# A change to a kernel

A Trainium2 kernel in raw Bass. Each change is traced through the code before it is run; then its result is given, and at the end why.

## The inputs

From the reference program:

~~~python
kernel_name = 'mk_adaln_d1_jaxref_r8_e04ca5'
~~~

The reference program's inputs, by name, type and shape:

~~~text
L0_attn_x: float32 [8, 256, 256]
L0_attn_qkv_w: float32 [768, 256]
L0_attn_proj_w: float32 [256, 256]
L0_attn_proj_b: float32 [256]
L0_ffn_gate_w: float32 [16, 256]
L0_ffn_w1: bfloat16 [16, 176, 256]
L0_ffn_w2: bfloat16 [16, 256, 176]
L0_ffn_w3: bfloat16 [16, 176, 256]
L0_ffn_sw1: bfloat16 [352, 256]
L0_ffn_sw2: bfloat16 [256, 352]
L0_ffn_sw3: bfloat16 [352, 256]
L0_c: float32 [8, 256]
L0_wmod: float32 [256, 1536]
~~~

## The kernel

This version passes the check below. Parts that the changes do not touch are left out, as marked.

~~~python
from contextlib import ExitStack
import concourse.bass as bass
import numpy as np
from concourse import mybir
F32 = mybir.dt.float32
I32 = mybir.dt.int32
BF16 = mybir.dt.bfloat16
ALU = mybir.AluOpType
ACT = mybir.ActivationFunctionType
AX = mybir.AxisListType
B, N, D = 8, 256, 256
T = B * N
P = 128
C = D // P
TT = T // P
U = N // P
HEADS, HD, WIN = 32, 8, 8
QB = 16
KB = 2 * QB
GH = 8
OC = GH * HD
G = D // OC
BL = P // QB
# ... lines 24 to 26 left out
E, I, SI, TOPK = 16, 176, 352, 2
IH = I // 2
SK = -(-SI // P)
PARTS = 3
PB = 32 * PARTS
NS = (T * TOPK + E * (P - 1)) // P
RING = 4
GT = 4
GROUPS = TT // GT
STAGE = E * SI
EXACT = 3
ROUND = (0, TT - 3 * U, TT)
ROUNDS = len(ROUND) - 1
MOST = max(z - a for a, z in zip(ROUND, ROUND[1:]))
WARM = 30
ZEROED = B
PIECE = 1024
# ... lines 44 to 53 stand in the diff
BCW = P + U * BL * QB + 2 * P
def build(nc, x, wqkvT, projT, proj_b, cT, wmod, gateT, w13T, w2T, sw13T, sw2T, cf, cb, out):
    ctx = ExitStack()
    with ctx:
        def sb(name, shape, dt=F32):
            return ctx.enter_context(nc.sbuf_tensor(name, shape, dt))
        def sem(name):
            return ctx.enter_context(nc.semaphore(name))
        class Region:
            def __init__(self, tensor):
                self.tensor, self.at = tensor, 0
            def take(self, pattern, shape, dt=F32):
                n = int(np.prod([v for v in shape])) * (2 if dt == BF16 else 4) // 4
                v = self.tensor[:, self.at:self.at + n]
                self.at += n
                assert self.at <= self.tensor.shape[1]
                if dt != F32:
                    v = v.bitcast(dt)
                if len(shape) == 1:
                    return v
                names = pattern.split()
                return v.rearrange(f"p ({pattern}) -> p {pattern}", **dict(zip(names[1:], shape[1:])))
# ... lines 76 to 80 left out
        late = Region(second_region)
        last = Region(second_region)
        xT_region = sb("xT_region", [P, C * T])
        xT = xT_region[:, :].rearrange("p (c t) -> p c t", c=C)
        early = Region(xT_region)
        early.at = C * T - 11 * D
        xs = sb("xs", [P, TT, D])
        cft = sb("cft", [P, FCW])
# ... lines 89 to 101 left out
        gbb = sb("gbb", [P, B, D])
# ... lines 103 to 110 left out
        xn = attn.take("u d", (U, D,))
        hT = attn.take("c n", (C, N,))
        region = sb("region", [P, 12288])
        at = C * GH * N
        qbd = region[:, 0:at].rearrange("p (c h n) -> p c h n", c=C, h=GH)
        kT = attn.take("c n", (C, PADN,))
        qT = attn.take("c n", (C, N,))
        vS = attn.take("u d", (U, D,))
        S = region[:, at:at + 2048].rearrange("p (u g q) -> p u g q", u=U, g=GH)
        PT = region[:, at + 2048:at + 4096].rearrange("p (u g q) -> p u g q", u=U, g=GH)
        vbd = region[:, at + 4096:at + 8192].rearrange("p (b o f) -> p b o f", o=G, f=OC)
        vbd_h = region[:, at + 4096:at + 8192].rearrange("p (b m h) -> p b m h", m=KB, h=GH)
        mx = sb("mx", [P, U, NBLK])
        rsum = attn.take("u c t", (U, C, P,))
        w13_late = region[:, 0:STAGE // 2].bitcast(BF16)
        w13 = [v.rearrange("p (e i) -> p e i", e=E) for v in (staged, w13_late)]
        yk = region[:, 0:TOPK * TT * D].rearrange("p (k t d) -> p k t d", k=TOPK, t=TT)
        w2 = sb("w2", [IH, 2, E, D])
# ... lines 129 to 137 stand in the diff
        cand = sb("cand", [P, MOST, E])
        oh = sb("oh", [P, TOPK, TT, E])
        ohb = sb("ohb", [P, TT + 1, E], BF16)
        top = sb("top", [P, TOPK, TT])
        rtop = sb("rtop", [P, TOPK, TT])
        gatew = sb("gatew", [P, TOPK, TT])
        den = sb("den", [P, TT])
        have = sb("have", [P, E])
        tiles_of = sb("tiles_of", [P, ROUNDS + 1, E])
        behind = sb("behind", [P, ROUNDS + 1, E])
# ... lines 148 to 184 stand in the diff
        addmask = cbt[:, P:P + U * BL * QB].rearrange("p (u x q) -> p u x q", u=U, q=2 * QB)
        bank = [ctx.enter_context(nc.psum_tensor(f"bank{i}", [P, 1024], F32)) for i in range(4)]
        SP = [bank[0], bank[1]]
        SPV = [SP[u][:, :].rearrange("p (x h y t) -> p x h y t", x=BL // 2, h=GH, y=2) for u in range(U)]
        ZP = [bank[2][:, u * 512:u * 512 + D].rearrange("p (c t) -> p c t", c=C) for u in range(U)]
        SM = [SP[u][:, 0:D].rearrange("p (c t) -> p c t", c=C) for u in range(U)]
        M0 = bank[3][:, 0:512]
        M1 = bank[3][:, 512:1024]
        M = [M0, M1]
        MB = [M[u][:, 0:C * P].rearrange("p (c t) -> p c t", c=C) for u in range(U)]
        LG = M1[:, C * P:C * P + U * E].rearrange("p (u e) -> p u e", u=U)
        def pair(n):
            return bank[(n + (n >= SK * AHEAD)) % 2]
        def SA(n):
            return pair(n)[:, 0:GT * P]
        def SB(n):
            return pair(n)[:, 512:512 + GT * P]
        def UP(s):
            return bank[0][:, (s % 2) * 512:(s % 2) * 512 + 2 * I]
        def RTP(s):
            return bank[1][:, (s % 2) * 512:(s % 2) * 512 + C * P]
        def HT(s):
            return bank[2][0:IH, (s % 2) * 512:(s % 2) * 512 + 2 * P].rearrange("p (k t) -> p k t", t=P)
# ... lines 208 to 217 stand in the diff
            "st", "mv", "ve", "rs", "xn", "mu", "h"))
        xT_p, xT_s, lg_p, lg_s = (sem(n) for n in ("xT_p", "xT_s", "lg_p", "lg_s"))
        ld_g, ld_sw, ld_ew, ld_late = (sem(n) for n in ("ld_g", "ld_sw", "ld_ew", "ld_late"))
        su_p, su_s, su_m, sy_p, sy_s, sh_s = (sem("s" + n) for n in ("u_p", "u_s", "u_m", "y_p", "y_s", "h_s"))
        rt, ohb_s, rank_p, rank_s, pos_s, gate_s, row_w = (sem(n) for n in (
            "rt", "ohb_s", "rank_p", "rank_s", "pos_s", "gate_s", "row_w"))
# ... lines 224 to 230 stand in the diff
        hi_s, less_s, mid_s, lo_s = (sem("part_" + n) for n in ("hi", "less", "mid", "lo"))
        fetch = [sem(f"fetch{k}") for k in range(RING)]
        put = [sem(f"put{k}") for k in range(RING)]
        ld_y = [sem(f"ld_y{k}") for k in range(B)]
        f_a, f_b, f_c, f_d, f_e = (sem("f_" + n) for n in "abcde")
        ld_c, ld_cf, ld_qkv, ld_cb, ld_wp = (sem("ld_" + n) for n in ("c", "cf", "qkv", "cb", "wp"))
        warm_s = sem("warm_s")
        ld_x = [sem(f"ld_x{k}") for k in range(B)]
        ld_wm = [sem(f"ld_wm{k}") for k in range(3)]
        mod_c = sem("mod_c")
        c_exp, c_den, c_inv, c_silu = (sem("c_" + n) for n in ("exp", "den", "inv", "silu"))
        mod_p, mod_r, g_sgn, g_abs, g_fin, modT_p, modT_s, mod_st, mod_ld, ld_gb = (sem(n) for n in (
            "mod_p", "mod_r", "g_sgn", "g_abs", "g_fin", "modT_p", "modT_s", "mod_st", "mod_ld", "ld_gb"))
        pads, v_z, q_e, v_w, v_e, pb_s = (sem(n) for n in ("pads", "v_z", "q_e", "v_w", "v_e", "pb_s"))
        ln_st, ln_mv, ln_ve, ln_rs, ln_xn = (sem("ln_" + n) for n in ("st", "mv", "ve", "rs", "xn"))
        hT_p, hT_s, q_p, q_s, k_p, k_s, v_p, v_s = (sem(n) for n in (
            "hT_p", "hT_s", "q_p", "q_s", "k_p", "k_s", "v_p", "v_s"))
        s_p, s_m, s_t, s_mx, s_sub = (sem("s_" + n) for n in ("p", "m", "t", "mx", "sub"))
        pt_p, pt_s, sm_p, z_p, z_r, o_s, pr_p, ga_s, x1_s = (sem(n) for n in (
            "pt_p", "pt_s", "sm_p", "z_p", "z_r", "o_s", "pr_p", "ga_s", "x1_s"))
        st_out = sem("st_out")
        block = ctx.enter_context(nc.Block())
        def wait(eng, s, v):
            if not (isinstance(v, int) and v <= 0):
                eng.wait_ge(s, v)
# ... lines 256 to 260 left out
        def _(sp):
            sp.dma_start(cts[:, :, :], cT.rearrange("(c p) b -> p c b", p=P)).then_inc(ld_c, 16)
            wmod_t = wmod.rearrange("(c p) n -> p c n", p=P)
            def load_wmod(k):
                sp.dma_start(wms[:, :, k * 512:(k + 1) * 512], wmod_t[:, :, k * 512:(k + 1) * 512]).then_inc(ld_wm[k], 16)
            def load_x(b):
                sp.dma_start(xs[:, U * b:U * b + U, :], x_t[:, U * b:U * b + U, :]).then_inc(ld_x[b], 16)
# ... lines 268 to 272 left out
            sp.wait_ge(pads, 4)
            for k in range(2):
                for r in (0, WIN + N):
                    sp.dma_start(vd[k, r:r + WIN], vbd[0:WIN, 0].rearrange("p o f -> p (o f)")).then_inc(v_z, 16)
            def spread_q(b):
                wait(sp, q_s, b + 1)
                wait(sp, s_p, U * b)
                for h in range(GH // 2 if b == 0 else GH):
                    sp.dma_start(qbd[h:P:GH, :, h, :], qT[h:P:GH, :, :]).then_inc(q_e, 16)
            def values_out(b):
                wait(sp, v_s, b + 1)
                wait(sp, v_e, 16 * G * (b - 1))
                sp.dma_start(vd[b % 2, WIN:WIN + N].rearrange("(u p) d -> p u d", p=P), vS[:, :, :]).then_inc(v_w, 16)
            def values_in(b):
                wait(sp, v_w, 16 * (b + 1))
                wait(sp, z_p, U * b)
                for o in range(G):
                    rows = vd[b % 2, :, OC * o:OC * (o + 1)]
                    sp.dma_start(vbd[KB * o:KB * (o + 1), :, o, :],
                                 bass.AP(rows.tensor, rows.offset, [[D, KB], [QB * D, N // QB], [1, OC]])).then_inc(v_e, 16)
            def modulation(b):
                wait(sp, l2_h, b - 1)
                wait(sp, mod_ld, 16 * b)
                sp.dma_start(modb[:, b % 2, :], moddram[b, 2 * D:5 * D].partition_broadcast(P)).then_inc(mod_ld, 16)
            spread_q(0)
            sp.wait_ge(v_z, 16 * 4)
            values_out(0)
            sp.wait_ge(g_fin, 1)
            sp.dma_start(moddram, modrow[:, :]).then_inc(mod_st, 16)
            values_in(0)
            load_x(2)
            sp.wait_ge(mod_st, 16)
# ... lines 305 to 312 left out
                if b + 1 < B:
                    modulation(b + 1)
                    values_in(b + 1)
            sp.dma_start(gbb[:, :, :], bass.AP(moddram.tensor, moddram.offset + 5 * D,
                                               [[0, P], [6 * D, B], [1, D]])).then_inc(ld_gb, 16)
# ... lines 318 to 336 stand in the diff
                sp.dma_start(out_t[b], xs[:, U * b:U * b + U, :]).then_inc(st_out, 16)
            sp.wait_ge(st_out, 16 * B)
        @block.gpsimd
        def _(gp):
            gp.memset(pb[:, :], 0.0).then_inc(pads, 1)
            gp.memset(kT[:, :, :], 0.0).then_inc(pads, 1)
            gp.wait_ge(c_silu, 1)
            gp.memset(qbd, 0.0).then_inc(pads, 1)
# ... lines 345 to 351 stand in the diff
            gp.memset(behind[:, 0], 0.0)
            gp.memset(apart[:, 4], 0.0).then_inc(pads, 1)
            gp.wait_ge(ld_cf, 16)
            def rstd1(b):
                wait(gp, ln_ve, b + 1)
                gp.tensor_tensor(rstd[:, :], ve[:, :], nhalf, ALU.pow).then_inc(ln_rs, 1)
            def rstd2(b):
                wait(gp, l2_ve, b + 1)
                gp.tensor_tensor(rstd2s[:, :], ve2[:, :], nhalf, ALU.pow).then_inc(l2_rs, 1)
            def modulated(b):
                wait(gp, l2_xn, b + 1)
# ... lines 363 to 368 stand in the diff
                gp.tensor_tensor(hx[:, U * b:U * b + U, :], h2[:, :, :],
                                 modb[:, b % 2, D:2 * D].unsqueeze(1).to_broadcast([P, U, D]), ALU.add).then_inc(l2_h, 1)
            def place_rows(r, i):
                if i == 0:
                    gp.wait_ge(pos_s, r + 1)
# ... lines 374 to 380 stand in the diff
                if after > 1:
                    rstd1(it + 2)
                if not first:
                    modulated(it - 1)
                if after == 0:
# ... lines 386 to 392 stand in the diff
            rstd2(B - 1)
            for i in range(FIRST, TOPK * ROUND[1]):
                place_rows(0, i)
# ... lines 396 to 403 stand in the diff
                                      oob_is_err=False).then_inc(put[s % RING], 16)
            for s in range(NS):
                give(s)
        @block.scalar
        def _(act):
            act.dma_start(cft[:, :], cf).then_inc(ld_cf, 16)
# ... lines 410 to 414 left out
            act.wait_ge(pads, 1)
# ... lines 416 to 426 left out
            def keep_q(b):
                wait(act, q_p, b + 1)
                wait(act, q_e, 16 * GH * b)
                act.activation(qT[:, :, :].rearrange("p c n -> p (c n)"), M1, ACT.Copy).then_inc(q_s, 1)
            def keep_k(b):
                wait(act, k_p, b + 1)
                if b == 0:
                    act.wait_ge(pads, 2)
                wait(act, s_p, U * b)
                act.activation(kT[:, :, WIN:WIN + N], M0.rearrange("p (c n) -> p c n", c=C), ACT.Copy).then_inc(k_s, 1)
            def keep_v(b):
                wait(act, v_p, b + 1)
                wait(act, v_w, 16 * b)
                act.activation(vS[:, :, :].rearrange("p u d -> p (u d)"), M1, ACT.Copy).then_inc(v_s, 1)
            def turned_h(b):
# ... lines 442 to 444 left out
                for u in range(U):
                    t = U * b + u
                    last = act.activation(xT[:, :, t * P:(t + 1) * P], MB[u], ACT.Copy)
# ... lines 448 to 450 left out
                act.activation(score[:, U * b:U * b + U, :], LG, ACT.Exp, scale=-1.0).then_inc(lg_s, 1)
            def exponent(it, u):
                n = U * it + u
                wait(act, pt_p, n + 1)
                wait(act, z_p, n - U + 1)
# ... lines 456 to 462 stand in the diff
                n = STAGE // 2
                act.dma_start(staged[:, k * n:(k + 1) * n], w13T[:, k * n:(k + 1) * n]).then_inc(ld_ew, 16)
            def piece(i):
                if i < C:
                    act.wait_ge(ld_sw, 32)
                    last = act.activation(sw13[:, i], sw13_came[:, i], ACT.Copy)
                elif i == C:
                    last = act.activation(sw2[:, :, :].rearrange("p f d -> p (f d)"), sw2_came, ACT.Copy)
                else:
                    k, j = divmod(i - C - 1, E * D // PIECE)
                    act.wait_ge(ld_w2[k], 16)
                    at = slice(j * PIECE, (j + 1) * PIECE)
                    if k == 1:
                        act.wait_ge(wide_s, C + 1 + E * D // PIECE)
                    last = act.activation(w2[:, k].rearrange("p e d -> p (e d)")[:, at], w2_came[k][:, at], ACT.Copy)
                last.then_inc(wide_s, 1)
# ... lines 479 to 504 left out
            act.wait_ge(pads, 7)
# ... lines 506 to 511 left out
            act.wait_ge(pads, 4)
# ... lines 513 to 518 left out
            def silu_g(n):
                p = SI - (SK - 1) * P if n % SK == SK - 1 else P
                wait(act, su_p, n + 1)
                wait(act, su_m, n - 1)
                act.activation(act_g[0:p, n % 2, :], SA(n)[0:p], ACT.Silu).then_inc(su_s, 1)
            silu_g(0)
            turned_h(B - 1)
            silu_g(1)
            gate_exp(B - 1)
            silu_g(2)
            act.wait_ge(z_p, TT)
# ... lines 530 to 535 stand in the diff
                act.activation(act_s[:, s % 2, :], UP(s)[:, 0:I], ACT.Silu).then_inc(silu_s, 1)
            def high(s):
                wait(act, rT_p, s + 1)
                wait(act, up_p, s - 1)
                act.activation(parts[:, s % 2, 0], RTP(s), ACT.Copy).then_inc(hi_s, 1)
            def middle(s):
                wait(act, less_s, s + 1)
                act.activation(parts[:, s % 2, 1], rest[:, s % 2], ACT.Copy).then_inc(mid_s, 1)
            def result(s):
                wait(act, y_p, s + 1)
                wait(act, put[s % RING], 16 * (s // RING))
                act.activation(yo[:, s % RING, :], YP(s), ACT.Copy).then_inc(yo_s, 1)
# ... lines 548 to 556 left out
            for s in range(NS):
# ... lines 558 to 567 left out
            def scaled_y(b):
                act.wait_ge(ld_y[b], 16 * TOPK)
# ... lines 570 to 582 left out
        def _(dve):
            def stats(xt, k):
# ... lines 585 to 592 left out
                dve.tensor_scalar(ve[:, :], mv[:, :, 1], EPS, None, ALU.add).then_inc(ln_ve, 1)
# ... lines 594 to 606 left out
            dve.tensor_scalar(csig[:, :, :], csig[:, :, :], 1.0, None, ALU.add).then_inc(c_den, 1)
# ... lines 608 to 610 left out
            dve.tensor_tensor(cts[:, :, :], cts[:, :, :], csig[:, :, :], ALU.mult).then_inc(c_silu, 1)
            dve.wait_ge(mod_p, 1)
            dve.tensor_copy(modrow[:, 0:D], bank[0][0:B, 0:D])
            dve.tensor_scalar(modrow[:, D:2 * D], bank[0][0:B, D:2 * D], 1.0, None, ALU.add).then_inc(mod_c, 1)
# ... lines 615 to 621 left out
            dve.tensor_copy(modrow[:, 5 * D:6 * D], bank[1][0:B, D:2 * D]).then_inc(mod_r, 1)
# ... lines 623 to 637 left out
            def by_window(it, u):
# ... lines 639 to 641 left out
                dve.tensor_tensor(S[:, u].rearrange("p g (m t) -> p (g m) t", t=QB),
                                  SP[u][:, :].rearrange("p (m t) -> p m t", t=QB),
                                  window.unsqueeze(1).to_broadcast([P, BL * GH, QB]), ALU.mult).then_inc(s_m, 1)
# ... lines 645 to 650 left out
            def less_maximum(it, u):
# ... lines 652 to 654 left out
                dve.tensor_reduce(mx[:, u], sv, AX.X, ALU.max).then_inc(s_mx, 1)
                wait(dve, s_mx, n + 1)
                dve.tensor_tensor(S[:, u].rearrange("p g (k j) -> p (g k) j", j=KB), sv,
                                  mx[:, u, :].unsqueeze(2).to_broadcast([P, NBLK, KB]), ALU.subtract).then_inc(s_sub, 1)
            def over_sum(it, u):
# ... lines 660 to 665 left out
                dve.tensor_tensor(OT[:, u], ZP[u], rsum[:, u], ALU.mult).then_inc(o_s, 1)
            def residual(it, u):
# ... lines 668 to 670 left out
                dve.tensor_tensor(ao[:, u], SP[u][:, 512:512 + D], modb[:, it % 2, 0:D], ALU.mult).then_inc(ga_s, 1)
                wait(dve, ga_s, n + 1)
                dve.tensor_tensor(xs[:, n, :], xs[:, n, :], ao[:, u], ALU.add).then_inc(x1_s, 1)
            def ln2_stats(it):
# ... lines 675 to 683 left out
                dve.tensor_scalar(ve2[:, :], mv2[:, :, 1], EPS, None, ALU.add).then_inc(l2_ve, 1)
# ... lines 685 to 692 left out
            def link(ins):
                links[0] += 1
                ins.then_inc(rt, 1)
                dve.wait_ge(rt, links[0])
# ... lines 697 to 713 left out
            def chosen(r):
                a, z = ROUND[r], ROUND[r + 1]
                dve.tensor_tensor(ohb[:, a:z, :], oh[:, 0, a:z], oh[:, 1, a:z], ALU.add).then_inc(ohb_s, 1)
            def ranked(r):
# ... lines 718 to 720 left out
                link(dve.tensor_tensor(score[:, a:z], ranks[:, 0:n * E].rearrange("p (t e) -> p t e", e=E),
                                       have[:, :].unsqueeze(1).to_broadcast([P, n, E]), ALU.add))
                dve.tensor_tensor(have[:, :], have[:, :], ranks[:, n * E:(n + 1) * E], ALU.add).then_inc(rank_s, 1)
                dve.wait_ge(rank_s, r + 1)
            new, shift, diff, keep, last_shift = (apart[:, q] for q in range(5))
            def new_tiles(r):
                link(dve.tensor_scalar(cnti[:, :], have[:, :], float(P - 1), None, ALU.add))
                link(dve.tensor_scalar(cnti[:, :], cnti[:, :], P.bit_length() - 1, None, ALU.arith_shift_right))
                link(dve.tensor_copy(tiles_of[:, r + 1], cnti[:, :]))
                link(dve.tensor_tensor(new, tiles_of[:, r + 1], tiles_of[:, r], ALU.subtract))
                link(dve.tensor_tensor_scan(behind[:, r + 1], one, new, behind[:, r, E - 1:E], ALU.mult, ALU.add))
                link(dve.tensor_tensor(shift, behind[:, r + 1], tiles_of[:, r + 1], ALU.subtract))
                link(dve.tensor_tensor(diff, last_shift, shift, ALU.subtract))
            def placed(r):
                a, z = ROUND[r], ROUND[r + 1]
                n = [P, z - a, E]
                rank, near = score[:, a:z], cand[:, 0:z - a]
                link(dve.scalar_tensor_tensor(near, rank, 1.0 / P,
                                              tiles_of[:, r].unsqueeze(1).to_broadcast(n), ALU.mult, ALU.is_lt))
                link(dve.tensor_tensor(near, near, diff.unsqueeze(1).to_broadcast(n), ALU.mult))
                link(dve.tensor_tensor(near, near, shift.unsqueeze(1).to_broadcast(n), ALU.add))
# ... lines 742 to 747 stand in the diff
                link(dve.scalar_tensor_tensor(keep, new, 0.0, diff, ALU.is_gt, ALU.mult))
                link(dve.tensor_tensor(last_shift, last_shift, keep, ALU.subtract))
            def main(it, first, after):
                if after == 0:
                    ranked(0)
# ... lines 753 to 778 left out
                if after:
                    by_window(it + 1, 0)
                    turn_s(it + 1, 0)
                residual(it, 1)
            def modulated(b):
# ... lines 784 to 789 stand in the diff
                dve.tensor_tensor(hx[:, U * b:U * b + U, :], h2[:, :, :],
                                  modb[:, b % 2, D:2 * D].unsqueeze(1).to_broadcast([P, U, D]), ALU.add).then_inc(l2_h, 1)
            dve.wait_ge(ld_pb, 16 * PARTS)
            dve.tensor_copy(pb3[:, :], pb[:, :]).then_inc(pb_s, 1)
            for k in range(1, PARTS):
                dve.wait_ge(pb_s, 2 * k - 1)
                for q in range(k, PARTS):
                    a = slice(32 * q, 32 * q + 32)
# ... lines 798 to 800 left out
                for q in range(k, PARTS):
                    a = slice(32 * q, 32 * q + 32)
                    last = dve.tensor_copy(pb3[a, :], pb[a, :])
                last.then_inc(pb_s, 1)
            by_window(0, 0)
            turn_s(0, 0)
            over(main)
# ... lines 808 to 887 stand in the diff
                wait(dve, lo_s, s - 1)
                dve.tensor_tensor(rest[:, s % 2], RTP(s), parts[:, s % 2, 0], ALU.subtract).then_inc(less_s, 1)
            def low(s):
                wait(dve, mid_s, s + 1)
                dve.tensor_tensor(parts[:, s % 2, 2], rest[:, s % 2], parts[:, s % 2, 1], ALU.subtract).then_inc(lo_s, 1)
            def hidden(s):
                wait(dve, silu_s, s + 1)
                wait(dve, ht_p, s - 1)
                dve.tensor_tensor(hid[:, s % 2, :], act_s[:, s % 2, :], UP(s)[:, I:2 * I], ALU.mult).then_inc(hid_s, 1)
            def turned_hidden(s):
                wait(dve, ht_p, s + 1)
                wait(dve, y_p, s - 1)
                dve.tensor_copy(hT2[0:IH, s % 2], HT(s)).then_inc(ht_s, 1)
            less_high(0)
            less_high(1)
            low(0)
            low(1)
            less_high(2)
            hidden(0)
# ... lines 907 to 912 stand in the diff
                    low(s + 3)
                if s + 2 < NS:
# ... lines 915 to 920 stand in the diff
                    k = U * b + u
                    last = dve.scalar_tensor_tensor(yk[:, 0, k], yk[:, 1, k], gatew[:, 1, k:k + 1], yk[:, 0, k],
                                                    ALU.mult, ALU.add)
                last.then_inc(f_b, 1)
            def with_shared(t):
                dve.wait_ge(f_b, t // U + 1)
                dve.wait_ge(sy_p, t + 1)
                dve.tensor_tensor(yk[:, 0, t], YP(t), yk[:, 0, t], ALU.add).then_inc(sy_s, 1)
# ... lines 929 to 935 stand in the diff
                dve.wait_ge(f_c, b + 1)
                dve.wait_ge(sh_s, min(U * b + U, GT * AHEAD))
                v = xs[:, U * b:U * b + U, :]
                dve.tensor_tensor(v, v, yk[:, 0, U * b:U * b + U, :], ALU.add).then_inc(f_d, 1)
            times_b(6)
            times_b(7)
            times_b(8)
            for k in range(RING):
                dve.wait_ge(put[k], 16 * len(range(k, NS, RING)))
            times_b(9)
            combine(0)
            times_b(10)
            combine(1)
            modulated_y(0)
            times_b(11)
# ... lines 951 to 980 left out
        def _(pe):
# ... lines 982 to 1104 left out
            def up_shared(n):
                g, f = divmod(n, SK)
                p = SI - (SK - 1) * P if f == SK - 1 else P
                wait(pe, su_m, n - 1)
# ... lines 1109 to 1112 left out
                last.then_inc(su_p, 1)
            def count(r):
                pe.wait_ge(ohb_s, r + 1)
                pe.wait_ge(k_s, B)
                a, z = ROUND[r], ROUND[r + 1]
                n = z - a
                pe.matmul(ranks[:, 0:n * E], before, ohb[:, a:z, :].rearrange("p t e -> p (t e)"),
                          start=True, stop=False, skip_group_check=True)
                for t in range(n):
                    last = pe.matmul(ranks[:, (t + 1) * E:(n + 1) * E].rearrange("p (t e) -> p t e", e=E), onesb,
                                     ohb[:, a + t, :].unsqueeze(1).to_broadcast([P, n - t, E]), start=False,
                                     stop=t == n - 1, skip_group_check=True)
                last.then_inc(rank_p, 1)
            def main(it, first, after):
# ... lines 1127 to 1146 left out
                if not after:
                    pe.wait_ge(wide_s, C + 1)
                    pe.wait_ge(ga_s, TT - 1)
# ... lines 1150 to 1157 left out
            make_v(0)
            pe.wait_ge(mod_r, 1)
            pe.wait_ge(ld_cb, 16)
            scores(0, 0)
            over(main)
# ... lines 1163 to 1194 stand in the diff
                for c in range(C):
                    last = pe.transpose(RTP(s)[:, c * P:(c + 1) * P], rows[:, s % RING, c * P:(c + 1) * P], ident)
                last.then_inc(rT_p, 1)
            held = [pe.alloc_register(f"expert_of_tile{k}") for k in range(RING)]
            later = [pe.alloc_register(f"expert_of_late_tile{k}") for k in range(RING)]
            experts = [None] * NS
            def load_experts(i):
                regs = (held, later)[i % 2][:NS - RING * i]
                pe.reg_load(regs, expert[0:1, 1 + RING * i:1 + RING * i + len(regs)])
                experts[RING * i:RING * i + len(regs)] = [pe.snap(r, min_val=0, max_val=E - 1) for r in regs]
# ... lines 1205 to 1212 left out
            def turn_hidden(s):
                wait(pe, hid_s, s + 1)
                wait(pe, ht_s, s - 1)
                for k in range(2):
                    last = pe.transpose(HT(s)[:, k, :], hid[:, s % 2, k * IH:(k + 1) * IH], ident)
                last.then_inc(ht_p, 1)
            def down(s):
                wait(pe, ht_s, s + 1)
                wait(pe, yo_s, s - 1)
                for k in range(2):
                    last = pe.matmul(YP(s), hT2[0:IH, s % 2, k, :], w2[:, k, bass.ds(experts[s], 1), :],
                                     start=k == 0, stop=k == 1)
                last.then_inc(y_p, 1)
            pe.wait_ge(su_m, SK * AHEAD)
            pe.wait_ge(ld_ew, 32)
            pe.wait_ge(ld_late, 16)
            pe.wait_ge(wide_s, 11)
            pe.wait_ge(exp_s, 1)
# ... lines 1231 to 1237 left out
            for s in range(NS):
                turn_hidden(s)
                if s == NS - 1:
                    up_shared(SK * AHEAD)
                if s + 2 < NS:
                    if (s + 2) % RING == 0:
                        load_experts((s + 2) // RING)
                    up(s + 2)
# ... lines 1246 to 1252 stand in the diff
            pe.wait_ge(yo_s, NS)
            for g in range(AHEAD, GROUPS):
                down_shared(g)
_OUT = (B, N, D)
def kernel(**inputs):
    import numpy as np
# ... lines 1259 to 1261 left out
    a = {k: np.asarray(v) for k, v in inputs.items()}
    row = np.arange(P)
    t, j = np.arange(QB), np.arange(KB)
    d = j[:, None] - WIN - t[None, :]
    inside = (d >= -WIN) & (d < WIN)
    m = np.where(inside, (WIN - np.abs(d) / 2.0) / WIN * HD ** -0.5, 1.0)
    cf = np.zeros((P, FCW), np.float32)
    cf[:, slice(*FC["ident"])] = np.eye(P)
    cf[:, slice(*FC["window"])] = np.tile(m, (G, 1))
# ... lines 1271 to 1280 stand in the diff
    cb[:, BCW - 2 * P:BCW - P] = row[:, None] < row[None, :]
    cb[:, BCW - P:] = 1.0
    key = QB * np.arange(U * BL)[:, None] + j[None, :] - WIN
    ok = inside[:, None, :] & ((key >= 0) & (key < N)).T[:, :, None]
    cb[:, P:P + U * BL * QB] = np.tile(np.where(ok, 0.0, -1e30).reshape(KB, -1), (G, 1))
    cb = cb.astype(ml_dtypes.bfloat16)
    o, e, h = np.meshgrid(np.arange(G), np.arange(HD), np.arange(GH), indexing="ij")
    head_first = ((o * GH + h) * HD + e).ravel()
    j, e, w = np.meshgrid(np.arange(G), np.arange(HD), np.arange(GH), indexing="ij")
    by_four = ((w * G + j) * HD + e).ravel()
    w, j, e = np.meshgrid(np.arange(GH), np.arange(G), np.arange(HD), indexing="ij")
    head_last = ((w * G + j) * HD + e).ravel()
    wqkv = a["L0_attn_qkv_w"]
    wqkvT = np.concatenate([wqkv[k * D + order] for k, order in enumerate((head_first, head_first, by_four))], axis=0).T
    w13 = np.concatenate([a["L0_ffn_w1"], a["L0_ffn_w3"]], axis=1)
    sw13 = np.concatenate([a["L0_ffn_sw1"], a["L0_ffn_sw3"]], axis=0)
    sw2 = np.zeros((SK * P, D), a["L0_ffn_sw2"].dtype)
    sw2[:SI] = a["L0_ffn_sw2"].T
    arrays = {
        "gateT": a["L0_ffn_gate_w"].T,
        "w13T": w13.reshape(E, 2 * I, C, P).transpose(3, 2, 0, 1).reshape(P, -1),
        "w2T": a["L0_ffn_w2"].reshape(E, D, 2, IH).transpose(3, 2, 0, 1),
# ... lines 1303 to 1321 left out
~~~

## The check

Each version is built for the chip and then run in the instruction-level simulator with its race detector on. The run must end, and the outputs must be finite and agree with the reference within bounds. A version can fail by a data race, a semaphore race, a deadlock, NaN or inf, wrong values, a read of memory that it has not written, or a refusal by the build. The simulator fills memory that was never written with NaN and refuses most reads of bytes that still belong to an earlier tile. The race detector takes semaphore waits and drains, with what follows from them, as order. Queue order serves between TensorE's matmuls and transposes, except in the row-tile case below; on another engine it does not order a compute instruction's write after an earlier compute instruction's read, whatever the distance. It also counts as data races, when nothing orders them, two engines on one PSUM bank and 32-partition quadrant, reads included; two matmuls from different row tiles of one tiling mode into one bank and quadrant; and two Pool instructions in which different Q7 cores both read or both write the same 16 partitions, the cores being counted from each operand's start partition. A wait on an engine's compute instruction covers its earlier compute instructions. Most reads of SBUF or PSUM bytes last written under another tensor's name are refused, padding included.

## Change 1, to the kernel above

~~~diff
--- before.py
+++ after.py
@@ -44,10 +44,10 @@
 PIECES = ((), (0, 1), (2, 3), (4, 5), (6, 7), (8, 9), (10,), ())
 AHEAD = 2
 NONE = 8192
+RW = D + 2
 FC = {}
 _w = 0
-for _n, _k in (("ident", P), ("window", QB), ("octets", KB), ("nhalf", 2), ("rev", E), ("lane", P), ("tile", NS),
-               ("turn", TOPK * TT), ("row1", 1), ("one", E)):
+for _n, _k in (("ident", P), ("window", QB), ("octets", KB), ("nhalf", 2), ("rev", E), ("row", 1), ("token", TT), ("one", E)):
     FC[_n] = (_w, _w + _k)
     _w += _k
 FCW = _w
@@ -129,9 +129,10 @@
         OT = attn.take("u c t", (U, C, P,))
         ao = attn.take("u d", (U, D,))
         h2 = sb("h2", [P, U, D])
-        hx = sb("hx", [P, TT, D])
+        hxw = sb("hxw", [P, TT, RW])
+        hx = hxw[:, :, 0:D]
         gws = sb("gws", [P, C, E])
-        zeros = sb("zeros", [P, D])
+        zeros = sb("zeros", [P, RW])
         sw13 = sb("sw13", [P, C, 2 * SI])
         sw2 = sb("sw2", [P, SK, D])
         score = sb("score", [P, TT, E])
@@ -148,37 +149,36 @@
         apart = sb("apart", [P, 5, E])
         cnti = sb("cnti", [P, E], I32)
         pos = sb("pos", [P, TOPK * TT])
-        posi = sb("posi", [P, 3, TOPK * TT], I32)
-        posf = sb("posf", [P, 2, TOPK * TT])
+        posi = sb("posi", [P, 1, TOPK * TT], I32)
         act_g = late.take("j t", (2, GT * P,))
         hid_g = late.take("j f t", (2, SK, GT * P,))
-        yg = late.take("j d", (2, D,))
-        lane_oh = [xT[:, k, 0:T // 2].bitcast(BF16).rearrange("p (t l) -> p t l", l=P) for k in range(TOPK)]
-        tile_oh = late.take("k s", (TOPK * TT, NS,), BF16)
-        val = late.take("k v s", (TOPK * TT, 2, NS,), BF16)
-        owner = late.take("s e", (NS, E,))
-        slot = sb("slot", [P, 4, NS])
+        kept = region[:, TOPK * TT * D:TOPK * TT * D + GT * AHEAD * D].rearrange("p (t d) -> p t d", d=D)
+        owner = late.take("e", (ROUNDS * E,))
+        owners = late.take("j", (1,))
+        diagonal = late.take("s", (NS + NS % 2,), BF16)[:, 0:NS]
+        left_of = sb("left_of", [P, NS])
         sloti = sb("sloti", [P, NS], I32)
         expert = sb("expert", [P, NS + 2], I32)
-        rows = last.take("j d", (RING, D,))
+        at_rows = (TOPK * TT + GT * AHEAD) * D
+        rows = region[:, at_rows:at_rows + RING * RW].rearrange("p (j d) -> p j d", d=RW)
         parts = last.take("j m t", (2, EXACT, C * P,), BF16)
         rest = last.take("j t", (2, C * P,))
         act_s = last.take("j w", (2, I,))
         hid = last.take("j w", (2, I,))
         hT2 = last.take("j k t", (2, 2, P,))
+        last.at = late.at
         yo = last.take("j d", (RING, D,))
-        came = hx[:, U:].rearrange("p t d -> p (t d)").bitcast(BF16)
+        came = hxw[:, U:].rearrange("p t d -> p (t d)").bitcast(BF16)
         sw13_came = came[:, 0:C * 2 * SI].rearrange("p (c i) -> p c i", c=C)
         sw2_came = came[:, C * 2 * SI:C * 2 * SI + SK * D]
         w2_came = [w2[:, 1].rearrange("p e d -> p (e d)").bitcast(BF16)[:, 0:E * D],
-                   hx[0:IH, TT // 2:].rearrange("p t d -> p (t d)").bitcast(BF16)]
-        STAGED = {1: 3, 4: 8, 5: 9, 6: 10, 7: 11}
+                   hxw[0:IH, TT // 2:].rearrange("p t d -> p (t d)").bitcast(BF16)[:, 0:E * D]]
+        STAGED = {1: 3, 4: 9, 5: 10, 6: 11, 7: 11}
         ident = cft[:, FC["ident"][0]:FC["ident"][1]]
         window = cft[:, FC["window"][0]:FC["window"][1]]
         octets = cft[:, FC["octets"][0]:FC["octets"][1]]
         nhalf = cft[:, FC["nhalf"][0]:FC["nhalf"][1]]
-        rev, lane, tileno, turn, row1, one = (cft[:, FC[n][0]:FC[n][1]] for n in (
-            "rev", "lane", "tile", "turn", "row1", "one"))
+        rev, rowno, token, one = (cft[:, FC[n][0]:FC[n][1]] for n in ("rev", "row", "token", "one"))
         identb = cbt[:, 0:P]
         before = cbt[:, BCW - 2 * P:BCW - P]
         onesb = cbt[:, BCW - P:BCW]
@@ -208,10 +208,10 @@
         def YP(s):
             return bank[3][:, (s % 2) * 512:(s % 2) * 512 + D]
         ranks = M0[:, C * P:C * P + (MOST + 1) * E]
-        sitting = bank[2][:, 512:512 + 2 * NS]
+        owned_by = bank[2][:, 0:NS]
         vd = nc.dram_tensor("vd", [2, PADN, D], F32, kind="Internal").ap()
         moddram = nc.dram_tensor("moddram", [B, 6 * D], F32, kind="Internal").ap()
-        hslots = nc.dram_tensor("hslots", [NS * P, D], F32, kind="Internal").ap()
+        hslots = nc.dram_tensor("hslots", [NS * P, RW], F32, kind="Internal").ap()
         hslots_t = hslots.rearrange("(s p) d -> p s d", p=P)
         yrows = nc.dram_tensor("yrows", [TOPK * T, D], F32, kind="Internal").ap()
         l2_st, l2_mv, l2_ve, l2_rs, l2_xn, l2_mu, l2_h = (sem("l2_" + n) for n in (
@@ -224,7 +224,7 @@
         row_z = sem("row_z")
         wide_s = sem("wide_s")
         ld_w2 = [sem(f"ld_w2{k}") for k in range(2)]
-        val_s, slot_p, who_s, exp_s = (sem(n) for n in ("val_s", "slot_p", "who_s", "exp_s"))
+        own_s, own_p, exp_s, base_s, sya_s, to_s = (sem(n) for n in ("own_s", "own_p", "exp_s", "base_s", "sya_s", "to_s"))
         up_p, silu_s, hid_s, ht_p, ht_s, y_p = (sem("m_" + n) for n in ("up", "silu", "hid", "ht", "hts", "y"))
         ld_pb = sem("ld_pb")
         rT_p, yo_s = (sem(n) for n in ("rT_p", "yo_s"))
@@ -318,19 +318,18 @@
             def load_rows(s):
                 if s == 0:
                     sp.wait_ge(row_w, 16 * TOPK * TT)
-                if s == 0:
-                    sp.wait_ge(su_m, SK * AHEAD)
                 wait(sp, rT_p, s - RING + 1)
+                wait(sp, to_s, s - RING + 1)
                 sp.dma_start(rows[:, s % RING, :], hslots[P * s:P * s + P]).then_inc(fetch[s % RING], 16)
             for s in range(NS):
                 load_rows(s)
-            y_t = yrows.rearrange("(k b u p) d -> b p k u d", k=TOPK, u=U, p=P)
+            y_t = yrows.rearrange("(b u p k) d -> b p k u d", k=TOPK, u=U, p=P)
             sp.wait_ge(y_p, NS)
             for k in range(RING):
                 sp.wait_ge(put[k], 16 * len(range(k, NS, RING)))
             for b in range(B):
                 for k in range(TOPK):
-                    sp.dma_start(yk[:, k, U * b:U * b + U, :], y_t[b, :, k]).then_inc(ld_y[b], 16)
+                    sp.dma_start(yk[:, k, U * b:U * b + U, :], y_t[b, :, TOPK - 1 - k]).then_inc(ld_y[b], 16)
             out_t = out.rearrange("(b u p) d -> b p u d", u=U, p=P)
             for b in range(B):
                 sp.wait_ge(f_d, b + 1)
@@ -345,7 +344,9 @@
             gp.memset(vbd, 0.0).then_inc(pads, 1)
             gp.memset(ones_row[:, :], 1.0)
             gp.memset(ohb[:, :, :], 0.0).then_inc(pads, 1)
-            gp.memset(zeros[:, :], 0.0).then_inc(pads, 1)
+            gp.memset(zeros[:, 0:D], 0.0)
+            gp.memset(zeros[:, D:D + 1], float(NONE))
+            gp.memset(zeros[:, D + 1:], 0.0).then_inc(pads, 1)
             gp.memset(expert[:, :], 0)
             gp.memset(have[:, :], 0.0)
             gp.memset(tiles_of[:, 0], 0.0)
@@ -363,6 +364,7 @@
                 wait(gp, mod_ld, 16 * (b + 1))
                 if b in STAGED:
                     gp.wait_ge(wide_s, STAGED[b])
+                gp.tensor_copy(hxw[:, U * b:U * b + U, D], token[:, U * b:U * b + U])
                 gp.tensor_tensor(h2[:, :, :], h2[:, :, :],
                                  modb[:, b % 2, 2 * D:3 * D].unsqueeze(1).to_broadcast([P, U, D]), ALU.mult).then_inc(l2_mu, 1)
                 wait(gp, l2_mu, b + 1)
@@ -374,7 +376,7 @@
                 k, t = divmod(i, ROUND[r + 1] - ROUND[r])
                 t += ROUND[r]
                 gp.indirect_dma_start(hslots, bass.IndirectOffsetOnAxis(ap=posi[:, 0, k * TT + t:k * TT + t + 1], axis=0),
-                                      hx[:, t, :], None).then_inc(row_w, 16)
+                                      hxw[:, t, :], None).then_inc(row_w, 16)
             def main(it, first, after):
                 if not first:
                     rstd2(it - 1)
@@ -386,7 +388,7 @@
                     gp.wait_ge(row_z, 16 * ZEROED)
                     for i in range(FIRST):
                         place_rows(0, i)
-            FIRST = 6
+            FIRST = 4
             rstd1(0)
             rstd1(1)
             over(main)
@@ -396,8 +398,7 @@
             for i in range(TOPK * (ROUND[2] - ROUND[1])):
                 place_rows(1, i)
             def give(s):
-                if s == 0:
-                    gp.wait_ge(who_s, 2)
+                wait(gp, to_s, s + 1)
                 wait(gp, yo_s, s + 1)
                 gp.indirect_dma_start(yrows, bass.IndirectOffsetOnAxis(ap=sloti[:, s:s + 1], axis=0),
                                       yo[:, s % RING, :], None, bounds_check=TOPK * T - 1,
@@ -456,7 +457,7 @@
                 act.activation(PT[:, u].rearrange("p h q -> p (h q)"), SP[u][:, :], ACT.Exp).then_inc(pt_s, 1)
             def zero(k):
                 a, z = k * NS // ZEROED, (k + 1) * NS // ZEROED
-                act.dma_start(hslots_t[:, a:z], zeros[:, :].unsqueeze(1).to_broadcast([P, z - a, D])).then_inc(row_z, 16)
+                act.dma_start(hslots_t[:, a:z], zeros[:, :].unsqueeze(1).to_broadcast([P, z - a, RW])).then_inc(row_z, 16)
             def load_second(k):
                 act.dma_start(w2_came[k], w2T[:, k].rearrange("p e d -> p (e d)")).then_inc(ld_w2[k], 16)
             def load_first(k):
@@ -530,6 +531,9 @@
             act.dma_start(w13_late, w13T[:, STAGE:]).then_inc(ld_late, 16)
             for n in range(3, SK * AHEAD):
                 silu_g(n)
+            for t in range(GT * AHEAD):
+                wait(act, sy_p, t + 1)
+                act.activation(kept[:, t], YP(t), ACT.Copy).then_inc(sya_s, 1)
             def silu(s):
                 wait(act, up_p, s + 1)
                 wait(act, hid_s, s - 1)
@@ -742,6 +746,8 @@
                 link(dve.scalar_tensor_tensor(near, near, float(P), rank, ALU.mult, ALU.add))
                 link(dve.tensor_tensor(oh[:, :, a:z], oh[:, :, a:z],
                                        near.unsqueeze(1).to_broadcast([P, TOPK, z - a, E]), ALU.mult))
+                dve.wait_ge(wide_s, STAGED[B - 1])
+                dve.tensor_copy(hxw[:, a:z, D + 1], rtop[:, 0, a:z])
                 pos_r = pos[:, :].rearrange("p (k t) -> p k t", k=TOPK)[:, :, a:z]
                 link(dve.tensor_reduce(pos_r, oh[:, :, a:z], AX.X, ALU.add))
                 dve.tensor_copy(posi[:, 0].rearrange("p (k t) -> p k t", k=TOPK)[:, :, a:z], pos_r).then_inc(pos_s, 1)
@@ -784,6 +790,7 @@
                 dve.wait_ge(l2_xn, b + 1)
                 dve.wait_ge(mod_ld, 16 * (b + 1))
                 dve.wait_ge(wide_s, STAGED[b])
+                dve.tensor_copy(hxw[:, U * b:U * b + U, D], token[:, U * b:U * b + U])
                 dve.tensor_tensor(h2[:, :, :], h2[:, :, :],
                                   modb[:, b % 2, 2 * D:3 * D].unsqueeze(1).to_broadcast([P, U, D]), ALU.mult).then_inc(l2_mu, 1)
                 dve.wait_ge(l2_mu, b + 1)
@@ -808,80 +815,57 @@
             ln2_stats(B - 1)
             ln2_apply(B - 1)
             modulated(B - 1)
-            TK = TOPK * TT
             def gates():
                 link(dve.tensor_tensor(den[:, :], top[:, 0], top[:, 1], ALU.add))
                 link(dve.reciprocal(den[:, :], den[:, :]))
                 dve.tensor_tensor(gatew[:, :, :], top[:, :, :], den[:, :].unsqueeze(1).to_broadcast([P, TOPK, TT]),
                                   ALU.mult).then_inc(gate_s, 1)
-            def owners(r):
-                link(dve.tensor_tensor(owner[:, :, :], tileno.unsqueeze(2).to_broadcast([P, NS, E]),
-                                       behind[:, r + 1].unsqueeze(1).to_broadcast([P, NS, E]), ALU.is_ge))
-                link(dve.tensor_reduce(slot[:, 2 + r], owner[:, :, :], AX.X, ALU.add))
+            def behinds():
+                link(dve.tensor_tensor(owner, rowno.to_broadcast([P, ROUNDS * E]),
+                                       behind[:, 1:].rearrange("p r e -> p (r e)"), ALU.is_ge))
+                link(dve.tensor_reduce(owners, owner, AX.X, ALU.add))
+                dve.tensor_scalar(diagonal, ident[:, 0:NS], owners, None, ALU.mult).then_inc(own_s, 1)
             def owned():
-                link(dve.tensor_tensor(slot[:, 2], slot[:, 2], slot[:, 3], ALU.add))
-                link(dve.tensor_copy(expert[:, 1:NS + 1], slot[:, 2]))
+                dve.wait_ge(own_p, 1)
+                link(dve.tensor_copy(expert[:, 1:NS + 1], owned_by))
                 dve.tensor_scalar(expert[:, 1:NS + 1], expert[:, 1:NS + 1], E - 1, None, ALU.bitwise_and).then_inc(exp_s, 1)
-            def lanes():
-                dve.wait_ge(pos_s, ROUNDS)
-                link(dve.tensor_scalar(posi[:, 1], posi[:, 0], P - 1, None, ALU.bitwise_and))
-                link(dve.tensor_scalar(posi[:, 2], posi[:, 0], P.bit_length() - 1, None, ALU.arith_shift_right))
-                link(dve.tensor_copy(posf[:, :, :], posi[:, 1:3]))
-            def lane_onehot(k):
-                wait(dve, su_p, SK * AHEAD)
-                dve.tensor_tensor(lane_oh[k], lane.unsqueeze(1).to_broadcast([P, TT, P]),
-                                  posf[:, 0, k * TT:(k + 1) * TT].unsqueeze(2).to_broadcast([P, TT, P]), ALU.is_equal).then_inc(val_s, 1)
-            def tile_onehot():
-                link(dve.tensor_tensor(tile_oh[:, :, :], tileno.unsqueeze(1).to_broadcast([P, TK, NS]),
-                                       posf[:, 1].unsqueeze(2).to_broadcast([P, TK, NS]), ALU.is_equal))
-                dve.tensor_tensor(val[:, :, 0], tile_oh[:, :, :], turn.unsqueeze(2).to_broadcast([P, TK, NS]), ALU.mult)
-                dve.tensor_scalar(val[:, :, 1], tile_oh[:, :, :], row1, None, ALU.mult).then_inc(val_s, 1)
-            def who():
-                dve.wait_ge(slot_p, 1)
                 dve.wait_ge(exp_s, 1)
-                dve.tensor_copy(slot[:, 0:2], sitting.rearrange("p (k s) -> p k s", k=2)).then_inc(who_s, 1)
-                dve.wait_ge(who_s, 1)
-                link(dve.scalar_tensor_tensor(slot[:, 2], slot[:, 0], float(P), slot[:, 1], ALU.mult, ALU.add))
-                link(dve.tensor_scalar(slot[:, 3], slot[:, 1], 0.0, float(NONE), ALU.is_equal, ALU.mult))
-                dve.scalar_tensor_tensor(sloti[:, :], slot[:, 2], -1.0, slot[:, 3], ALU.add, ALU.add).then_inc(who_s, 1)
+                link(dve.tensor_scalar(left_of[:, :], expert[:, 1:NS + 1], -1.0, float(E), ALU.mult, ALU.add))
             def times_b(n):
                 p = SI - (SK - 1) * P if n % SK == SK - 1 else P
                 g, f = divmod(n, SK)
                 wait(dve, su_s, n + 1)
                 wait(dve, sy_p, GT * (g - 1))
                 dve.tensor_tensor(hid_g[0:p, g % 2, f, :], act_g[0:p, n % 2, :], SB(n)[0:p], ALU.mult).then_inc(su_m, 1)
-            def base(t):
-                wait(dve, sy_p, t + 1)
-                dve.tensor_tensor(yg[:, t % 2, :], YP(t), gbb[:, t // U, :], ALU.mult).then_inc(sy_s, 1)
-                wait(dve, sy_s, t + 1)
-                dve.tensor_tensor(xs[:, t, :], xs[:, t, :], yg[:, t % 2, :], ALU.add).then_inc(sh_s, 1)
-            def bases(g):
-                for t in range(GT * g, GT * g + GT):
-                    base(t)
-            dve.wait_ge(ld_gb, 16)
+            def base(i):
+                t, add = divmod(i, 2)
+                if i == 0:
+                    dve.wait_ge(ld_gb, 16)
+                if add:
+                    dve.wait_ge(base_s, t + 1)
+                    dve.tensor_tensor(xs[:, t, :], xs[:, t, :], kept[:, t], ALU.add).then_inc(sh_s, 1)
+                else:
+                    dve.wait_ge(sya_s, t + 1)
+                    dve.tensor_tensor(kept[:, t], kept[:, t], gbb[:, t // U, :], ALU.mult).then_inc(base_s, 1)
+            def goes_to(s):
+                wait(dve, fetch[s % RING], 16 * (s // RING + 1))
+                dve.scalar_tensor_tensor(sloti[:, s:s + 1], rows[:, s % RING, D + 1:D + 2], left_of[:, s:s + 1],
+                                         rows[:, s % RING, D:D + 1], ALU.is_equal, ALU.add).then_inc(to_s, 1)
             times_b(0)
-            owners(0)
             times_b(1)
             chances(1)
             pick(0, 1)
             pick(1, 1)
             chosen(1)
             times_b(2)
-            times_b(3)
             ranked(1)
             new_tiles(1)
             placed(1)
+            times_b(3)
+            behinds()
             times_b(4)
-            owners(1)
+            times_b(5)
             owned()
-            lanes()
-            times_b(5)
-            tile_onehot()
-            bases(0)
-            lane_onehot(0)
-            bases(1)
-            lane_onehot(1)
-            who()
             gates()
             def less_high(s):
                 wait(dve, hi_s, s + 1)
@@ -907,6 +891,8 @@
             low(2)
             less_high(3)
             hidden(1)
+            for s in range(4):
+                goes_to(s)
             for s in range(NS):
                 turned_hidden(s)
                 if s + 3 < NS:
@@ -915,6 +901,9 @@
                     hidden(s + 2)
                 if s + 4 < NS:
                     less_high(s + 4)
+                    goes_to(s + 4)
+                if 1 < s < 2 * GT * AHEAD + 2:
+                    base(s - 2)
             def combine(b):
                 dve.wait_ge(f_a, b + 1)
                 for u in range(U):
@@ -929,7 +918,7 @@
             def modulated_y(b):
                 dve.wait_ge(f_b, b + 1)
                 if b >= AHEAD * GT // U:
-                    dve.wait_ge(sy_s, U * b + U)
+                    dve.wait_ge(sy_s, U * b + U - GT * AHEAD)
                 v = yk[:, 0, U * b:U * b + U, :]
                 dve.tensor_tensor(v, v, gbb[:, b, :].unsqueeze(1).to_broadcast([P, U, D]), ALU.mult).then_inc(f_c, 1)
             def finish(b):
@@ -1163,32 +1152,33 @@
             def down_shared(g):
                 wait(pe, su_m, SK * (g + 1))
                 for i in range(GT):
-                    wait(pe, sy_s, GT * g + i - 1)
+                    if g < AHEAD:
+                        wait(pe, sya_s, GT * g + i - 1)
+                    else:
+                        wait(pe, sy_s, GT * (g - AHEAD) + i - 1)
                     for f in range(SK):
                         p = SI - (SK - 1) * P if f == SK - 1 else P
                         last = pe.matmul(YP(i), hid_g[0:p, g % 2, f, i * P:(i + 1) * P], sw2[0:p, f, :],
                                          start=f == 0, stop=f == SK - 1)
                     last.then_inc(sy_p, 1)
-            def sitters():
-                pe.wait_ge(val_s, 1 + TOPK)
-                for k in range(TOPK * TT):
-                    last = pe.matmul(sitting, lane_oh[k // TT][:, k % TT, :], val[:, k].rearrange("p v s -> p (v s)"),
-                                     start=k == 0, stop=k == TOPK * TT - 1)
-                last.then_inc(slot_p, 1)
+            def turn_owners():
+                pe.wait_ge(own_s, 1)
+                pe.matmul(owned_by, onesb, diagonal, start=True, stop=True).then_inc(own_p, 1)
             pe.wait_ge(ga_s, TT)
             up_shared(1)
             turn_h(B - 1)
             gate(B - 1)
             up_shared(2)
+            count(1)
             up_shared(3)
-            count(1)
             up_shared(4)
             up_shared(5)
             pe.wait_ge(lg_s, B)
             pe.wait_ge(rank_s, ROUNDS)
             for g in range(AHEAD):
                 down_shared(g)
-            sitters()
+                if g == 0:
+                    turn_owners()
             def turn_rows(s):
                 wait(pe, fetch[s % RING], 16 * (s // RING + 1))
                 wait(pe, less_s, s - 1)
@@ -1246,7 +1236,7 @@
                 if s + 4 < NS:
                     turn_rows(s + 4)
                 if s == 0:
-                    pe.wait_ge(sh_s, GT * AHEAD)
+                    pe.wait_ge(sya_s, GT * AHEAD)
                 down(s)
             for n in range(SK * AHEAD + 1, SK * GROUPS):
                 up_shared(n)
@@ -1271,10 +1261,8 @@
     cf[:, slice(*FC["octets"])] = (row // KB)[:, None] == (np.arange(KB) // HD)[None, :]
     cf[:, slice(*FC["nhalf"])] = -0.5
     cf[:, slice(*FC["rev"])] = E - np.arange(E)
-    cf[:, slice(*FC["lane"])] = row
-    cf[:, slice(*FC["tile"])] = np.arange(NS)
-    cf[:, slice(*FC["turn"])] = np.arange(TOPK * TT)
-    cf[:, slice(*FC["row1"])] = row[:, None] + 1
+    cf[:, slice(*FC["row"])] = row[:, None]
+    cf[:, slice(*FC["token"])] = TOPK * (row[:, None] + P * np.arange(TT))
     cf[:, slice(*FC["one"])] = 1.0
     cb = np.zeros((P, BCW), np.float32)
     cb[:, 0:P] = np.eye(P)
~~~

### Trace

1. Hunks in order.
- Constants: `RW = D + 2` = 258; `cft` fields lane, tile, turn and row1 become `row` (1) and `token` (16).
- `hx` becomes columns 0:256 of `hxw` [P,16,258]; `zeros` widens to 258.
- `posi` shrinks; `posf`, `slot`, `yg`, the one-hots and `val` go. `kept` appears in `region` and `rows` moves there; `owner` is reshaped; `owners`, `diagonal`, `left_of` appear; `parts`…`hT2` slide to the start of `second_region`, `yo` past `late.at`; `STAGED` changes.
- `owned_by` = `bank[2][:, 0:NS]`; `hslots` gets 258 columns; new semaphores own, base, sya, to.
- SP: `load_rows` swaps a `su_m` wait for `to_s`; `y_t` is reordered.
- Pool: three `zeros` memsets, a token copy, scatters of `hxw`, `FIRST` 4, `give` on `to_s`.
- ACT: wider zero DMA, a loop evacuating YP into `kept`.
- DVE: `rtop` copied to column 257, `behinds`/`owned`/`base`/`goes_to`. PE: `turn_owners`, `count(1)` earlier, `sya_s` waits.
- Host: the constants.

2. Sizes. NS = 6128//128 = 47. In `region` (12288 words) `yk` ends at 8192, `kept` at 10240, `rows` at 10240+1032 = 11272. It fits. In `second_region`, `late` reaches 1024+3072+32+1+24 = 4153, counted from 0, and `yo` ends at 5177; the old `late` reached 7616. Removed tensors outweigh the roughly 80 words added elsewhere.

3. Do `kept` and `rows` overwrite a live `vbd` (8192:12288)? ACT passes `act.wait_ge(z_p, TT)` before its `kept` loop. SP's first fetch waits `row_w` 512, hence `pos_s` 2, hence `count(1)`, which follows `pe.wait_ge(ga_s, TT)` on PE. All reads of `vbd` are over in both cases, and the tensor's name is the same.

4. Without SP's `su_m` wait, who guards the shared words? `parts` (0:768) and `rest` (768:1280) now cover `act_g`. ACT's `high(0)` waits `rT_p` 1; PE reaches `turn_rows(0)` after `down_shared(1)`, whose `wait(pe, su_m, SK * (g + 1))` demands 6. Both `act_g` reads and `hid_g` reads precede it; the Trainium skill's TensorE page says matmuls complete in program order. At the tail, `up_shared(6)` comes after `up(46)` and `turn_hidden(46)`, so `silu_g(6)` finds `parts` and `rest` finished. `times_b(6)` writes 1024:1536 (`rest`, `act_s`), after `su_s` 7, which follows `hid_s` 47. `times_b(7)` touches `hT2[0]` at 1984, but `up_shared(7)` follows `down(46)`.

5. `STAGED` with the 258 pitch. Half 1 of w2 lies in words 0:2048 from t=8; piece j reads 512j to 512j+512 and ends with `wide_s` 8+j. Batch 4 covers 0:516 → pieces 0,1 → 9. Batch 5 516:1032 → 10. Batch 6 1032:1548 → 11. Batch 7 → 11. The shared weights end at word 1088, in t=6, and 3 covers them. Could waiting for 9 in `modulated(4)` deadlock? It runs in it=5, and piece 8 is the first of `PIECES[5]`; `modulated(1)` in it=2 already waits for 3, piece 2, first of `PIECES[2]`. The position is the same. The ACT main body is left out.

6. Column writers of `hxw`. Column 256: Pool copies for batches 0–6, DVE for 7, each ahead of its `l2_h`. Column 257: DVE's copy precedes `.then_inc(pos_s, 1)`, and `place_rows` waits `pos_s` r+1. Round 0 takes t 0–9, round 1 t 10–15; the columns do not meet the transposes of 0:256. The DVE wait for 11 in `placed(0)` concerns ACT's it=6 pieces, already behind by it=7. Every scattered word is written. `cft` is waited for on Pool by `ld_cf`.

7. `turn_owners`. On partition s the count of `behind <= s` is the old owner sum; `diagonal` times `onesb` spreads it to all partitions, values at most 32, exact in bf16. `owned_by` shares bank 2 with HT(even); the first transpose there waits `hid_s` 1, which DVE raises after `owned()`. ZP[0] was read before `ga_s` 16.

8. Start order, hand run. PE: `up_shared(2)`, `count(1)` needs `ohb_s` 2; DVE gets there after `times_b(1)` and `lg_s` 8, PE having issued `gate(B-1)`. `up_shared(5)` needs `su_m` 4, `times_b(3)`, after `ranked(1)`; `count(1)` has already run. `down_shared(0)` at i=2 wants `sya_s` 1: ACT has `silu_g(5)` first, needing `su_m` 4, reached. `own_s` comes after `behinds`, which waits on nothing of PE beyond that. No cycle. M0 under `count(1)`: `ranks` is read before `rank_s` 2, awaited before YP writes.

9. YP and the counters. For tile t, PE waits `sya_s` t−1, so tile t−2 is evacuated; YP(0) and YP(1) are separate banks. `down(0)` waits `sya_s` 8. For g=2, `sy_s` counts from 0: `GT * (g - AHEAD) + i - 1`; `modulated_y(4)` waits 10−8 = 2. These agree with `with_shared` being the only remaining printed `sy_s` incrementer. `base(0..15)` runs for s=2..17, giving `sh_s` 8, which `finish` needs.

10. `goes_to` and the ring. `load_rows(4)` waits `rT_p` 1 and `to_s` 1, so both consumers of `fetch[0]`=16 have passed before the next increment. `goes_to(s+4)` follows `less_high(s+4)`, whose chain already needed that fetch. Last: s=42 gives 46, `to_s` 47. `left_of` is closed by `link`. Sharing a fetch semaphore between PE and DVE is therefore no semaphore race.

11. Values. `rev` = E−e suggests `rtop` is E−expert (`pick` is left out); `left_of` = E−expert. Equality marks the first choice: index 2·token+1. `y_t[b, :, TOPK - 1 - k]` reads 1 for k=0. Unfilled slots carry 8192 and 0; `left_of` is at least 1, so index 8192 exceeds the bound 4095 and is dropped. All 4096 rows are written once.

12. Operands: `scalar_tensor_tensor` reads SBUF only, starting at partition 0, with a [P,1] scalar; Pool touches no PSUM; the three `zeros` memsets end in the one `pads` increment, so its counts hold.

13. Weighing: no fault was found. The riskiest access is the reuse of `act_g` words by `parts` and of `vbd` words by `rows`; they are closed by `wait(pe, su_m, SK * (g + 1))` ahead of `turn_rows`, and by the `row_w` wait. Remaining doubt lies in left-out lines (`pick`, ACT main). A pass is forecast.

Verdict before the run: it passes the check (chance of passing: 79 in 100).

### Result

The version passed the check. It also gave the right result on a Trainium2 chip.

## Why change 1 passed

A near version failed with a data race:

~~~text
RaceCondition: Single-core race (core 0)
WRITE(yrows) without proper synchronization with prior op WRITE(yrows) that updates put0 to 16, but this WRITE only waited on put0 >= 0. Both are SDMA packets (numbered per (queue, engine) ring, over the whole run, in the order their producers registered them): prior is packet #32 on SWDGE queue 0 (qPoolDynamic) engine 1; current is packet #34 on SWDGE queue 0 (qPoolDynamic) engine 1: same ring (engine 1), but no packet from #32 up to (not including) #34 carries DMB or WB, and a bit on the later packet itself orders nothing before it. Remedy: DMB or WB on the earlier packet (or one between the [cut]
[cut]
~~~

From that version to this one:

~~~diff
--- before.py
+++ after.py
@@ -167,4 +167,5 @@
         hid = last.take("j w", (2, I,))
         hT2 = last.take("j k t", (2, 2, P,))
+        last.at = late.at
         yo = last.take("j d", (RING, D,))
         came = hxw[:, U:].rearrange("p t d -> p (t d)").bitcast(BF16)
@@ -827,7 +828,8 @@
             def owned():
                 dve.wait_ge(own_p, 1)
-                dve.tensor_scalar(left_of[:, :], owned_by, -1.0, float(ROUNDS * E), ALU.mult, ALU.add)
                 link(dve.tensor_copy(expert[:, 1:NS + 1], owned_by))
                 dve.tensor_scalar(expert[:, 1:NS + 1], expert[:, 1:NS + 1], E - 1, None, ALU.bitwise_and).then_inc(exp_s, 1)
+                dve.wait_ge(exp_s, 1)
+                link(dve.tensor_scalar(left_of[:, :], expert[:, 1:NS + 1], -1.0, float(E), ALU.mult, ALU.add))
             def times_b(n):
                 p = SI - (SK - 1) * P if n % SK == SK - 1 else P
~~~

The place most easily broken is the row index in `goes_to`. It adds one to the token's value in column `D` when column `D + 1`, copied from `rtop`, equals `left_of`. `pick` is left out; the passing result fits `rtop` = E − expert.

`behind` for round 1 starts from `behind[:, r, E - 1:E]`. So `owned_by`, summed over both rounds, is e for a round 0 tile of expert e and 16 + e for a round 1 tile. This version masks with `E - 1` first and takes `float(E)` minus `expert`: 16 − e in both rounds.

The near version used `float(ROUNDS * E)` minus `owned_by`. Round 1 tiles got 16 − e, but round 0 tiles got 32 − e, at least 17, which no `rtop` value reaches. Every filled lane of those tiles then targeted the even row, so both choices of a round 0 token wrote one row of `yrows`. The message reports that overlap: two SWDGE writes, the later having waited only on `put0 >= 0`. The colliding tiles are not named; likely two of the first four, since `yo` slot 0 waits for put 16 before reuse.

The deciding rule comes from the code and the message: `give` waits for no earlier scatter itself, and the reuse of `yo` orders only tile s + 4 and later tiles after tile s, so row indices must be unique. The Trainium skill's DMA page agrees that even on one queue of one engine a later descriptor may complete while an earlier one is still writing. The other line that differs, `last.at = late.at`, moves `yo` from words 2496:3520, inside `hid_g`, to 4153:5177; it changes no row index, and the message does not report it.

The trace in hindsight. The forecast was right. Step 11 decided it: `left_of` as "E−expert", one odd and one even row per token, "All 4096 rows are written once". It did not test the mask that makes this hold for both rounds, and step 13 ranked other accesses as riskiest. Step 4 holds on recount: `hid` starts at 1632 and `hT2` at 1984, and the write of `times_b(7)` covers 1536:2048, so it does reach `hT2[0]`. Step 11 rested on the left-out `pick` for `rtop`; the pass supports that reading. Step 13's doubt about `pick` and the ACT main is settled in the simulator and by the right result on the chip.

To carry over. When an expert or tile number from a sum over several rounds is compared with a per-token code, evaluate it for a tile of each round and confirm that every scattered row index stays unique.
